# A change to a kernel

A Trainium2 kernel in raw Bass. Each change is traced through the code before it is run; then its result is given, and at the end why.

## The inputs

From the reference program:

~~~python
kernel_name = 'mk_adaln_d1_jaxref_r4_9f3fa3'
~~~

The reference program's inputs, by name, type and shape:

~~~text
L0_attn_x: float32 [1, 4096, 256]
L0_attn_mem: float32 [64, 256]
L0_attn_wq: float32 [256, 256]
L0_attn_wk: float32 [256, 256]
L0_attn_wv: float32 [256, 256]
L0_attn_wo: float32 [256, 256]
L0_attn_w1: float32 [1024, 256]
L0_attn_b1: float32 [1024]
L0_attn_w2: float32 [256, 1024]
L0_attn_b2: float32 [256]
L0_attn_lin1: float32 [256, 256]
L0_attn_lin2: float32 [256, 256]
L0_attn_alpha: float32 []
L0_attn_theta: float32 []
L0_ffn_wg: float32 [64, 256]
L0_ffn_shared_w1: float32 [1536, 256]
L0_ffn_shared_w2: float32 [256, 768]
L0_ffn_expert_w1: float32 [64, 1536, 256]
L0_ffn_expert_w2: float32 [64, 256, 768]
L0_c: float32 [1, 256]
L0_wmod: float32 [256, 1536]
~~~

## The kernel

This version passes the check below. Parts that the changes do not touch are left out, as marked.

~~~python
import math
from contextlib import ExitStack
import concourse.bass as bass
from concourse import mybir
F32 = mybir.dt.float32
F32R = mybir.dt.float32r
BF16 = mybir.dt.bfloat16
I32 = mybir.dt.int32
U32 = mybir.dt.uint32
ALU = mybir.AluOpType
ACT = mybir.ActivationFunctionType
AX = mybir.AxisListType.X
P = 128
D = 256
DC = D // P
HID = 1024
HC = HID // P
HEADS = 4
DH = D // HEADS
MEM = 64
TOKENS = 4096
TILES = TOKENS // P
CH = 512
TPC = CH // P
CHUNKS = TOKENS // CH
# ... lines 26 to 28 left out
FFN = 768
# ... lines 30 to 33 left out
ROW = D + E + 1
# ... lines 35 to 38 left out
def wait_past(engine, sem, value):
    if isinstance(value, int) and value <= 0:
        return
    engine.wait_ge(sem, value)
# ... lines 43 to 45 left out
def flat(a):
    names = "abcd"[:len(a.shape) - 1]
    return a.rearrange(f"p {' '.join(names)} -> p ({' '.join(names)})")
# ... lines 49 to 51 left out
        ins = nc.tensor.matmul(out, a, b, start=first and i == 0, stop=last and i == 2, skip_group_check=True)
# ... lines 53 to 65 left out
def inverse_sqrt(dve, done, calls, y, var, t):
    ops = [
        lambda: dve.tensor_scalar(var, var, EPS, None, ALU.add),
        lambda: dve.tensor_scalar(t.bitcast(I32), var.bitcast(I32), 1, None, ALU.logical_shift_right),
        lambda: dve.tensor_scalar(y.bitcast(I32), t.bitcast(I32), -1.0, float(0x5F3759DF), ALU.mult, ALU.add),
    ] + [
        lambda: dve.tensor_tensor(t, y, y, ALU.mult),
        lambda: dve.scalar_tensor_tensor(out=t, in0=t, scalar=-0.5, in1=var, op0=ALU.mult, op1=ALU.mult),
        lambda: dve.scalar_tensor_tensor(out=y, in0=t, scalar=1.5, in1=y, op0=ALU.add, op1=ALU.mult),
    ] * RSQRT_STEPS
    for k, op in enumerate(ops):
        op().then_inc(done, 1)
        dve.wait_ge(done, calls * RSQRT_OPS + k + 1)
def shared_buffers(nc, ctx, inner):
    def sb(where, name, shape, dt=F32):
        return where.enter_context(nc.sbuf_tensor(name, shape, dt))
    return {
        "mod": sb(ctx, "mod", [P, 6, D]),
        "ident": sb(ctx, "ident", [P, P]),
# ... lines 85 to 87 left out
        "w1T": [sb(inner, f"w1T_{part}", [P, DC, HID], F32R) for part in ("high", "low")],
        "w2T": [sb(inner, f"w2T_{part}", [P, HC, D], F32R) for part in ("high", "low")],
# ... lines 90 to 94 left out
def memory_stage(nc, T, buf, psum, S):
    with ExitStack() as ctx:
        def sb(name, shape, dt=F32):
            return ctx.enter_context(nc.sbuf_tensor("a_" + name, shape, dt))
        def split(name, shape):
            return sb(name + "_high", shape, F32R), sb(name + "_low", shape, F32R)
        w1T, w2T, mod, ident, b1c, b2c = (buf[k] for k in ("w1T", "w2T", "mod", "ident", "b1c", "b2c"))
        wqk = sb("wqk", [P, 2, DC, D])
        wv = split("wv", [P, DC, D])
        woT = sb("woT", [P, DC, D])
        w2n = split("w2n", [P, DC, HID])
        b1row = sb("b1row", [P, HID])
# ... lines 107 to 114 left out
        masks = sb("masks", [P, 4, 2 * P])
        fill = sb("fill", [P, 2, ROW])
        slot_id = sb("slot_id", [P, 2], I32)
        dW1T = sb("dW1T", [P, DC, HID])
        dW2 = sb("dW2", [P, DC, HID])
        dz_sum = sb("dz_sum", [P, HID])
        db = sb("db", [P, HC + DC])
        om, dz, zb, sg = (buf["early"][:, p * HID:(p + 1) * HID] for p in range(4))
        stats = sb("stats", [P, TILES, 6])
        moments = sb("moments", [P, TILES, 2])
        rstd = sb("rstd", [P, TILES])
        half = sb("half", [P, TILES])
        offset = sb("offset", [P, TILES])
        x_in = [sb(f"x_in{p}", [P, D]) for p in range(2)]
        xm = sb("xm", [P, D])
# ... lines 130 to 135 left out
        logit = sb("logit", [P, HEADS, 2 * P])
        peak = sb("peak", [P, HEADS])
# ... lines 138 to 141 left out
        prob = sb("prob", [P, HEADS, 2 * P])
        probT = sb("probT", [P, HEADS, 2, P])
        oT = sb("oT", [P, DC, P])
        swa = sb("swa", [P, D])
# ... lines 146 to 165 stand in the diff
            return nc.tensor.matmul(out, lhsT, rhs, start=first, stop=last, skip_group_check=True)
        LAST = TILES
        w1_again = [flat(t[:]) for t in (prob, probT)]
        w2_again = [flat(logit[:]), zb]
# ... lines 170 to 178 left out
        def known(n, least):
            return not isinstance(n, int) or n >= least
        x_rows = T["x"]
        x_chunks = T["x"].rearrange("(c t p) d -> c p t d", p=P, t=TPC)
# ... lines 183 to 210 stand in the diff
                sp.wait_ge(S("xn"), n) if known(n, 1) else sp.wait_ge(S("xm"), 1)
                sp.dma_start(x_in[p][:], x_rows[bass.ds((n + 1) * P, P), :]).then_inc(S(f"x_in{p}"), 16)
# ... lines 213 to 222 left out
            def clear_slots(i):
                part = bass.ds(i * CLEARED, CLEARED)
                for half, rows in enumerate((P, CAP_B)):
                    sp.dma_start(slots[half * P:half * P + rows, part, :],
# ... lines 227 to 233 stand in the diff
                sp.dma_start(T["out"][TOKENS + half * P:TOKENS + half * P + rows, :], fill[0:rows, half, 0:D])\
                    .then_inc(S("spare_out"), 16)
            clear_slots(0)
            with sp.Fori(1, TILES // 2 - 1) as i:
# ... lines 238 to 245 left out
            for k in range(DC):
                sp.dma_start(w1_again[k], T["w1T"][:, k, :]).then_inc(S("w1_again"), 16)
            sp.wait_ge(S("prob_exp"), LAST + 1)
            sp.wait_ge(S("h"), LAST + 1)
            sp.wait_ge(S("om"), LAST + 1)
            for k in range(DC):
                sp.dma_start(w2_again[k], T["w2n"][:, k, :]).then_inc(S("w2_again"), 16)
            keep_swaT(LAST)
            sp.wait_ge(S("slots_out"), 2 * 16 * E // CLEARED)
            sp.wait_ge(S("spare_out"), 32)
            sp.wait_ge(S("xT_out"), 16 * TILES)
# ... lines 257 to 276 stand in the diff
                pool.affine_select(out=a, in_=a, compare_op=ALU.is_ge, fill=NEG, base=0,
                                   pattern=[[-1, P]], channel_multiplier=1)
                b = masks[:, m, prev * P:(prev + 1) * P]
                pool.affine_select(out=b, in_=b, compare_op=ALU.is_gt, fill=NEG, base=0,
                                   pattern=[[1, P]], channel_multiplier=-1).then_inc(S("banded"), 1)
            pool.wait_ge(S("banded"), 4)
# ... lines 283 to 294 stand in the diff
                    .then_inc(S(name), 1)
            def sums(m):
                pool.wait_ge(S("dz"), 2 * m + 2)
                wait_past(pool, S("dz_sum"), m)
                pool.tensor_tensor(dz_sum[:], dz_sum[:], dz[:], ALU.add).then_inc(S("dz_sum"), 1)
            def body(n, q, pairs):
                pool.wait_ge(S("xm_high"), n + 1)
                wait_past(pool, S("dW_mm"), 4 * n - 8)
                pool.tensor_tensor(xms[q][1][:], xm[:], xms[q][0][:].bitcast(F32), ALU.subtract)\
# ... lines 304 to 310 stand in the diff
                                   ALU.mult).then_inc(S("prob"), 1)
                pool.wait_ge(S("sg"), n + 1)
                wait_past(pool, S("hT_mm"), 2 * n)
                wait_past(pool, S("h_low"), n)
                pool.tensor_tensor(h[:], zb[:], sg[:], ALU.mult).then_inc(S("h"), 1)
                pool.wait_ge(S("om"), n + 1)
                pool.wait_ge(S("h"), n + 1)
                pool.tensor_tensor(om[:], h[:], om[:], ALU.mult).then_inc(S("h_om"), 1)
                pool.wait_ge(S("h_om"), n + 1)
                wait_past(pool, S("dz"), 2 * n)
                pool.tensor_tensor(gp[:], om[:], sg[:], ALU.add).then_inc(S("gp"), 1)
# ... lines 322 to 335 stand in the diff
        @block.scalar
        def _(act):
# ... lines 338 to 345 stand in the diff
                wait_past(act, S("xT_out"), (n - 1) * 16)
                act.copy(flat(xT[:]), bank(6, D)).then_inc(S("xT"), 1)
                wait_past(act, S("z_mm"), 2 * n)
                act.copy(flat(xTs[0][:]), bank(6, D)).then_inc(S("xT_high"), 1)
            def normalise(n, p, loads):
                act.wait_ge(S(f"x_in{p}"), loads * 16)
                m = n - 1
                act.activation(psum[6][:, D:2 * D], x_in[p][:], ACT.Identity, scale=rstd[:, bass.ds(m, 1)],
                               bias=offset[:, bass.ds(m, 1)]).then_inc(S("xn"), 1)
            def error_high(m, pm):
                act.wait_ge(S("e"), m + 1)
                wait_past(act, S("dW_mm"), 4 * m - 4 - 4 * pm)
                act.copy(es[pm][0][:], e[:]).then_inc(S("e_high"), 1)
                act.wait_ge(S("eT_mm"), m + 1)
                wait_past(act, S("dh_mm"), 2 * m)
                act.copy(flat(eT[0][:]), bank(2, D)).then_inc(S("eT_high"), 1)
                wait_past(act, S("swaT_out"), (m - 1) * 16)
# ... lines 363 to 368 stand in the diff
                       .then_inc(S("dz_high"), 1)
            def body(n, q, pairs):
# ... lines 371 to 373 left out
                if not known(n, 1):
                    act.wait_ge(S("kv_zero"), 1)
# ... lines 376 to 381 stand in the diff
                if known(n, 1):
                    error_high(n - 1, 1 - p)
                act.wait_ge(S("xm"), n + 1)
                wait_past(act, S("dW_mm"), 4 * n - 8)
                act.copy(xms[q][0][:], xm[:]).then_inc(S("xm_high"), 1)
# ... lines 387 to 396 left out
                wait_past(act, S("gp"), n)
                act.activation(sg[:], zb[:], ACT.Sigmoid).then_inc(S("sg"), 1)
                act.activation(om[:], zb[:], ACT.Sigmoid, scale=-1.0).then_inc(S("om"), 1)
                if n is not LAST:
# ... lines 401 to 406 stand in the diff
                for g in range(2):
                    act.wait_ge(S("hT_mm"), 2 * n + g + 1)
                    wait_past(act, S("pred_mm"), n)
                    act.copy(flat(hT[0][:, 4 * g:4 * g + 4, :]), bank(3 + g)).then_inc(S("hT_high"), 1)
                if n is not LAST:
                    turned(n + 1)
                if known(n, 1):
# ... lines 414 to 430 stand in the diff
            act.wait_ge(S("rates"), 1)
            for name, pieces in (("w2", w2_again), ("w1", w1_again)):
# ... lines 433 to 435 left out
            for g in range(4):
                if g == 2:
                    for k in range(DC):
                        act.wait_ge(S("w1_new"), k + 1)
                        act.copy(w1T[0][:, k, :], dW1T[:, k, :]).then_inc(S("w_high"), 1)
                act.wait_ge(S("w2T_mm"), g + 1)
                act.copy(flat(w2T[0][:, 2 * g:2 * g + 2, :]), bank(g)).then_inc(S("w_high"), 1)
        @block.vector
# ... lines 444 to 457 stand in the diff
            dve.wait_ge(S("ones"), 1)
# ... lines 459 to 497 stand in the diff
                dve.tensor_tensor(xn, xn, mod[:, 1, :], ALU.mult).then_inc(S("xm_scaled"), 1)
                dve.wait_ge(S("xT_mm"), n)
                dve.wait_ge(S("xm_low"), n)
                dve.wait_ge(S("xm_scaled"), n)
                dve.tensor_tensor(xm[:], xn, mod[:, 0, :], ALU.add).then_inc(S("xm"), 1)
# ... lines 503 to 516 left out
            def grad_z(m):
                dve.wait_ge(S("gp"), m + 1)
                wait_past(dve, S("dz_high"), 2 * m)
                wait_past(dve, S("dz_low"), 2 * m)
                wait_past(dve, S("dz_sum"), m)
                for g in range(2):
                    dve.wait_ge(S("dh_mm"), 2 * m + g + 1)
                    dve.tensor_tensor(dz[:, g * CH:(g + 1) * CH], bank((7, 0)[g]), gp[:, g * CH:(g + 1) * CH],
                                      ALU.mult).then_inc(S("dz"), 1)
# ... lines 526 to 531 left out
            def gather_dW(b, into, banks):
                for j in range(4):
# ... lines 534 to 536 left out
                    dve.tensor_tensor(part, part, bank(banks[j]), ALU.add).then_inc(S("dW"), 1)
            def body(n, q, pairs):
                p = q % 2
                first = not known(n, 1)
                mask = n if not known(n, 2) else 2 + p
                dve.wait_ge(S("qk_high"), n + 1)
                dve.tensor_tensor(flat(qT[1][:]), bank(0, D), flat(qT[0][:]).bitcast(F32), ALU.subtract)
# ... lines 544 to 550 stand in the diff
                    wait_past(dve, S("prob_exp"), n)
                    wait_apart(dve, S("s_mm"), n + 1, S("passed_dve"))
                    ins = dve.tensor_tensor_reduce(
                        out=logit[:, s, :], in0=psum[3 + s // 2][:, (s % 2) * D:(s % 2 + 1) * D], in1=masks[:, mask, :],
                        scale=float(DH) ** -0.5, scalar=-3e38, op0=ALU.add, op1=ALU.max, accum_out=peak[:, s:s + 1])
                    if s % 2:
                        ins.then_inc(S("peak"), 1)
# ... lines 558 to 564 stand in the diff
                    wait_past(dve, S("om"), n)
                    dve.tensor_tensor(zb[:, g * CH:(g + 1) * CH], bank(5 + g), b1row[:, g * CH:(g + 1) * CH], ALU.add)\
                       .then_inc(S("zb"), 1)
                dve.wait_ge(S("prob_exp"), n + 1)
# ... lines 569 to 576 stand in the diff
                    gather_dW(n - 2, dW1T if p else dW2, (1, 2, 3, 4))
                if n is not LAST:
                    modulate(n + 1)
                if not first:
                    grad_z(n - 1)
# ... lines 582 to 587 stand in the diff
                    dve.tensor_tensor(flat(hT[1][:, 4 * g:4 * g + 4, :]), bank(3 + g),
                                      flat(hT[0][:, 4 * g:4 * g + 4, :]).bitcast(F32), ALU.subtract)\
# ... lines 590 to 592 left out
                dve.tensor_copy(flat(oT[:]), bank(5, D)).then_inc(S("oT"), 1)
                if n is not LAST:
# ... lines 595 to 600 stand in the diff
                wait_past(dve, S("e_sum"), n)
                dve.tensor_tensor(e[:], bank(7, D), b2row[:], ALU.add).then_inc(S("pred"), 1)
                dve.wait_ge(S("pred"), n + 1)
                if first:
                    dve.tensor_tensor(e[:], e[:], swa[:], ALU.subtract).then_inc(S("e_raw"), 1)
                    dve.wait_ge(S("e_raw"), 1)
                    dve.memset(e[0:P - MEM, :], 0.0).then_inc(S("e"), 1)
                else:
                    dve.tensor_tensor(e[:], e[:], swa[:], ALU.subtract).then_inc(S("e"), 1)
                dve.wait_ge(S("h_high"), n + 1)
# ... lines 611 to 616 stand in the diff
            dve.tensor_scalar(step[:], theta[:], -1.0, None, ALU.mult).then_inc(S("rates"), 1)
            gather_dW(LAST - 1, dW1T, (3, 4, 5, 6))
# ... lines 619 to 624 left out
            for k in range(DC):
                dve.wait_ge(S("w2_kept"), k + 1)
                dve.scalar_tensor_tensor(out=dW2[:, k, :], in0=dW2[:, k, :], scalar=step[:, 0:1],
                                         in1=w2_again[k], op0=ALU.mult, op1=ALU.add).then_inc(S("w2_new"), 1)
            gather_dW(LAST + 1, dW1T, (5, 6, 7, 0))
            for k in range(DC):
                dve.wait_ge(S("dW"), 4 * LAST + 6 + 2 * k)
                dve.wait_ge(S("w1_kept"), k + 1)
                dve.scalar_tensor_tensor(out=dW1T[:, k, :], in0=dW1T[:, k, :], scalar=step[:, 0:1],
                                         in1=w1_again[k], op0=ALU.mult, op1=ALU.add).then_inc(S("w1_new"), 1)
            dve.wait_ge(S("db_mm"), 1)
            dve.tensor_scalar(db[:], bank(4, HC + DC), step[:, 0:1], None, ALU.mult).then_inc(S("db"), 1)
            dve.wait_ge(S("db"), 1)
            dve.scalar_tensor_tensor(out=b1c[:], in0=b1c[:], scalar=keep[:, 0:1], in1=db[:, 0:HC],
                                     op0=ALU.mult, op1=ALU.add)
            dve.scalar_tensor_tensor(out=b2c[:], in0=b2c[:], scalar=keep[:, 0:1], in1=db[:, HC:HC + DC],
                                     op0=ALU.mult, op1=ALU.add).then_inc(S("b_new"), 1)
# ... lines 642 to 665 stand in the diff
                pe.wait_ge(S("xm"), n + 1)
                wait_past(pe, S("zb"), 2 * n)
                for k in range(DC):
                    ins = turn(psum[6][:, k * P:(k + 1) * P], xm[:, k * P:(k + 1) * P])
# ... lines 670 to 678 left out
            def backward(m):
                pe.wait_ge(S("eT_low"), m + 1)
                if not known(m, 1):
                    pe.wait_ge(S("w2n_low"), 1)
# ... lines 683 to 709 left out
            def gradient(n, q):
# ... lines 711 to 714 left out
                for j in part:
# ... lines 716 to 719 left out
                    else:
                        pe.wait_ge(S("peak"), 2 * n + j - 1)
            def hidden_layer(n, g, ks):
                for k in ks:
                    ins = mm_split(nc, bank(5 + g), cut(xTs, slice(None), k, slice(None)),
                                   cut(w1T, slice(None), k, slice(g * CH, (g + 1) * CH)), k == 0, k == DC - 1)
                if ks[-1] == DC - 1:
                    ins.then_inc(S("z_mm"), 1)
            def body(n, q, pairs):
                first = not known(n, 1)
                if first:
                    pe.wait_ge(S("wqk_in"), 16)
                pe.wait_ge(S("xT"), n + 1)
                wait_past(pe, S("dz"), 2 * n - 2)
                for j in range(4):
                    for k in range(DC):
                        ins = mm(psum[0][:, j * P:(j + 1) * P], wqk[:, j // 2, k, (j % 2) * P:(j % 2 + 1) * P],
                                 xT[:, k, :], k == 0, k == DC - 1)
                ins.then_inc(S("qk_mm"), 1)
# ... lines 739 to 752 stand in the diff
                        for b in range(2):
                            rows = slice(b * DH, (b + 1) * DH)
# ... lines 755 to 762 stand in the diff
                    backward(n - 1)
                pe.wait_ge(S("prob"), n + 1)
# ... lines 765 to 774 left out
                for g in range(2):
                    if known(n, 2):
                        pe.wait_ge(S("dW"), 4 * n - 5 + g)
                    for b in range(4):
                        ins = turn(psum[3 + g][:, b * P:(b + 1) * P], h[:, (4 * g + b) * P:(4 * g + b + 1) * P])
# ... lines 780 to 785 stand in the diff
                for c in range(DC):
                    for t in range(2):
                        for b in range(2):
                            hd = 2 * c + b
                            ins = mm(psum[5][b * DH:(b + 1) * DH, c * P:(c + 1) * P],
                                     v[:, t, hd * DH:(hd + 1) * DH], probT[:, HEAD_AT[hd], t, :], t == 0, t == 1)
# ... lines 792 to 798 stand in the diff
                    ins = mm_split(nc, bank(7, D), cut(hT, slice(None), k, slice(None)),
                                   cut(w2T, slice(None), k, slice(None)), k == 0, k == HC - 1)
# ... lines 801 to 816 left out
            for j in gradient_w1(LAST + 1, (0,), (5, 6, 7, 0)):
                if j < 2:
                    pe.wait_ge(S("dW"), 4 * LAST + j - 1)
                else:
                    pe.wait_ge(S("dz"), 2 * LAST + 2)
            pe.wait_ge(S("dz_sum"), LAST + 1)
            pe.wait_ge(S("e_sum"), LAST + 1)
# ... lines 824 to 836 left out
def token_stage(nc, T, buf, psum, S):
    with ExitStack() as ctx:
        def sb(name, shape, dt=F32):
            return ctx.enter_context(nc.sbuf_tensor("b_" + name, shape, dt))
        def split(name, shape):
            return sb(name + "_high", shape, F32R), sb(name + "_low", shape, F32R)
        w1T, w2T, mod, ident, b1c, b2c = (buf[k] for k in ("w1T", "w2T", "mod", "ident", "b1c", "b2c"))
# ... lines 844 to 847 left out
        before = sb("before", [P, P], BF16)
# ... lines 849 to 857 left out
        om = sb("om", [P, TPC, D])
# ... lines 859 to 862 left out
        stats = sb("stats", [P, TPC, 6])
        moments = sb("moments", [P, TPC, 2])
        rstd = sb("rstd", [P, TPC])
        half = sb("half", [P, TPC])
# ... lines 867 to 886 left out
        def bank(b, n=CH):
            return psum[b][:, 0:n]
        def mm(out, lhsT, rhs, first, last):
            return nc.tensor.matmul(out, lhsT, rhs, start=first, stop=last, skip_group_check=True)
# ... lines 891 to 907 left out
        base = g2
        x_rows = T["x"].rearrange("(c t p) d -> p (c t) d", p=P, t=TPC)
# ... lines 910 to 918 left out
        def _(sp):
# ... lines 920 to 927 left out
            def load(c):
                wait_past(sp, S("x2"), c)
                sp.dma_start(x[:], x_rows[:, tiles(c), :]).then_inc(S("x_in"), 16)
            def store(c):
                sp.wait_ge(S("base"), 2 * c)
# ... lines 933 to 962 left out
        def _(pool):
# ... lines 964 to 967 left out
            pool.affine_select(out=before[:], in_=before[:], compare_op=ALU.is_gt, fill=0.0, base=0,
                               pattern=[[1, P]], channel_multiplier=-1)
# ... lines 970 to 995 left out
        def _(act):
# ... lines 997 to 1008 left out
            def late_shared(c, banks):
                def high(j):
# ... lines 1011 to 1384 left out
def expert_stage(nc, T, buf, psum, S):
    with ExitStack() as ctx:
        def sb(name, shape, dt=F32):
            return ctx.enter_context(nc.sbuf_tensor("c_" + name, shape, dt))
        mod, ident = buf["mod"], buf["ident"]
        w1 = [buf["early"][:, 0:DC * 2 * FFN].rearrange("p (k f) -> p k f", k=DC), sb("w1_1", [P, DC, 2 * FFN])]
# ... lines 1391 to 1399 left out
        def mm(out, lhsT, rhs, first, last):
            return nc.tensor.matmul(out, lhsT, rhs, start=first, stop=last, skip_group_check=True)
# ... lines 1402 to 1553 left out
def kernel(**inputs):
# ... lines 1555 to 1558 left out
    def split(w):
        k, n = w.shape
        return np.ascontiguousarray(w.reshape(k // P, P, n).transpose(1, 0, 2))
# ... lines 1562 to 1588 left out
    T = {k: nc.dram_tensor("in_" + k, v.shape, mybir.dt.from_np(v.dtype), kind="ExternalInput").ap()
         for k, v in arrays.items()}
    T["out"] = nc.dram_tensor("out_rows", (TOKENS + CAP, D), F32, kind="ExternalOutput").ap()
    T["xT"] = nc.dram_tensor("xT_tiles", (TOKENS, D), F32, kind="Internal").ap()
    T["swaT"] = nc.dram_tensor("swaT_tiles", (TOKENS, D), F32, kind="Internal").ap()
    T["slots"] = nc.dram_tensor("slots", (E * CAP, ROW), F32, kind="Internal").ap()
# ... lines 1595 to 1597 left out
~~~

## The check

Each version is built for the chip and then run in the instruction-level simulator with its race detector on. The run must end, and the outputs must be finite and agree with the reference within bounds. A version can fail by a data race, a semaphore race, a deadlock, NaN or inf, wrong values, a read of memory that it has not written, or a refusal by the build. The simulator fills memory that was never written with NaN and refuses most reads of bytes that still belong to an earlier tile.

## Change 1, to the kernel above

~~~diff
--- before.py
+++ after.py
@@ -146,20 +146,23 @@
         swaT = sb("swaT", [P, DC, P])
         h = flat(buf["last_row"][:])[:, 0:HID]
         e_sum = flat(buf["last_row"][:])[:, HID:HID + D]
-        hsp = [split(f"h{p}", [P, HID]) for p in range(2)]
         gp = sb("gp", [P, HID])
         hT = split("hT", [P, HC, P])
         e = sb("e", [P, D])
         es = [split(f"e{p}", [P, D]) for p in range(2)]
         eT = split("eT", [P, DC, P])
+        with ExitStack() as at_first:
+            raw = [at_first.enter_context(nc.sbuf_tensor(f"a_raw{i}", [P, HID], F32))[:] for i in range(8)]
         dzs = [split(f"dz{p}", [P, HID]) for p in range(2)]
-        wmod = [t[:].rearrange("p a b -> p (a b)").rearrange("p (k n) -> p k n", k=DC) for t in (logit, prob)]
-        wmod.append(probT[:].rearrange("p a b c -> p (a b c)").rearrange("p (k n) -> p k n", k=DC))
+        hsp = [split(f"h{p}", [P, HID]) for p in range(2)]
+        dz_raw, h_raw = raw[2:4], raw[6:8]
+        wmod = [a.rearrange("p (k n) -> p k n", k=DC) for a in raw[0:3]]
+        MOD_BANK = (7, 0, 7)
         wv_raw = h[:, 0:DC * D].rearrange("p (k n) -> p k n", k=DC)
-        clamp = h[:, 2 * D:4 * D].rearrange("p (k n) -> p k n", k=2)
+        clamp = raw[0][:, 0:2 * D].rearrange("p (k n) -> p k n", k=2)
         cond_w = e[:].rearrange("p (k n) -> p k n", k=DC)
-        x_pre = [a[:].rearrange("p (t d) -> p t d", t=TPC) for a in (om, gp, dz, dz_sum)]
-        PRE = len(x_pre)
+        x_pre = [a.rearrange("p (t d) -> p t d", t=TPC)
+                 for a in (dz_raw[1], h_raw[0], h_raw[1], dz_sum[:], dz_raw[0], dz_raw[1], dz_raw[0], dz_raw[1])]
         def bank(b, n=CH):
             return psum[b][:, 0:n]
         def mm(out, lhsT, rhs, first, last):
@@ -183,28 +186,27 @@
         block = ctx.enter_context(nc.Block())
         @block.sync
         def _(sp):
+            def load_chunk(c):
+                sp.dma_start(x_pre[c], x_chunks[c]).then_inc(S(f"x_pre{c}"), 16)
+            sp.dma_start(x_in[0][P - MEM:P, :], T["mem"]).then_inc(S("mem_in"), 16)
+            sp.dma_start(wqk[:], T["wqkT"]).then_inc(S("wqk_in"), 16)
             sp.dma_start(cond[:], T["c"]).then_inc(S("cond_in"), 16)
-            sp.dma_start(x_in[0][P - MEM:P, :], T["mem"]).then_inc(S("mem_in"), 16)
+            sp.dma_start(wv_raw, T["wvT"]).then_inc(S("wv_in"), 16)
+            for k in range(DC):
+                sp.dma_start(dW1T[:, k, :], T["w1T"][:, k, :]).then_inc(S(f"w1_in{k}"), 16)
+            sp.dma_start(b1row[:], T["b1row"]).then_inc(S("b1row_in"), 16)
             for j in range(3):
-                sp.dma_start(wmod[j], T["wmod"][:, :, j * CH:(j + 1) * CH]).then_inc(S("wmod_in"), 16)
-            def load_chunks(chunks):
-                for c in chunks:
-                    wait_past(sp, S("stats"), c - PRE + 1)
-                    sp.dma_start(x_pre[c % PRE], x_chunks[c]).then_inc(S(f"x_pre{c}"), 16)
-            load_chunks(range(0, 3))
-            sp.dma_start(wqk[:], T["wqkT"]).then_inc(S("wqk_in"), 16)
-            sp.dma_start(wv_raw, T["wvT"]).then_inc(S("wv_in"), 16)
-            sp.dma_start(dW1T[:], T["w1T"]).then_inc(S("w1_in"), 16)
-            sp.dma_start(b1row[:], T["b1row"]).then_inc(S("b1row_in"), 16)
+                sp.dma_start(wmod[j], T["wmod"][:, :, j * CH:(j + 1) * CH]).then_inc(S(f"wmod_in{j}"), 16)
+            load_chunk(0)
+            sp.dma_start(x_in[1][:], x_rows[0:P, :]).then_inc(S("x_in1"), 16)
             sp.dma_start(dW2[:].rearrange("p k n -> p (k n)"), T["w2T"].rearrange("p k n -> p (k n)"))\
               .then_inc(S("w2T_in"), 16)
             sp.dma_start(b2row[:], T["b2row"]).then_inc(S("b1row_in"), 16)
             sp.dma_start(woT[:], T["woT"]).then_inc(S("wo_in"), 16)
-            sp.dma_start(x_in[1][:], x_rows[0:P, :]).then_inc(S("x_in1"), 16)
-            load_chunks(range(3, 5))
-            sp.wait_ge(S("w_low"), 2)
+            sp.wait_ge(S("w_low"), 3)
             sp.dma_start(dW1T[:], T["w2n"]).then_inc(S("w2n_in"), 16)
-            load_chunks(range(5, CHUNKS))
+            for c in range(1, 4):
+                load_chunk(c)
             for name, into in (("b2c", b2c), ("b1c", b1c), ("alpha", alpha), ("theta", theta)):
                 sp.dma_start(into[:], T[name]).then_inc(S("small_in"), 16)
             def step(n, p):
@@ -227,7 +229,14 @@
                                  fill[0:rows, half, :].unsqueeze(1).to_broadcast([rows, CLEARED, ROW]))\
                         .then_inc(S("slots_out"), 16)
             step(0, 0)
+            sp.wait_ge(S("mod_mm"), 3)
+            load_chunk(4)
+            sp.wait_ge(S("stats"), 1)
+            load_chunk(5)
             step(1, 1)
+            for c in (6, 7):
+                sp.wait_ge(S("stats"), c - 1)
+                load_chunk(c)
             step(2, 0)
             sp.wait_ge(S("fill"), 1)
             for half, rows in enumerate((P, CAP_B)):
@@ -257,20 +266,21 @@
             sp.wait_ge(S("swaT_out"), 16 * TILES)
         @block.gpsimd
         def _(pool):
-            pool.memset(ident[:], 0.0)
+            pool.memset(ident[:], 0.0).then_inc(S("ident_zero"), 1)
+            pool.memset(x_in[0][0:P - MEM, :], 0.0)
+            pool.wait_ge(S("ident_zero"), 1)
+            pool.affine_select(out=ident[:], in_=ident[:], compare_op=ALU.not_equal, fill=1.0, base=0,
+                               pattern=[[-1, P]], channel_multiplier=1).then_inc(S("ident"), 1)
             pool.memset(ones[:], 1.0).then_inc(S("ones"), 1)
-            pool.memset(x_in[0][0:P - MEM, :], 0.0)
+            pool.wait_ge(S("mem_in"), 16)
+            pool.tensor_copy(xm[:], x_in[0][:]).then_inc(S("xm"), 1)
+            pool.memset(masks[:], 0.0).then_inc(S("zeroed"), 1)
             pool.memset(v[:, 1, :], 0.0)
-            pool.memset(e_sum[:], 0.0)
-            pool.memset(fill[:], 0.0)
-            pool.memset(masks[:], 0.0).then_inc(S("zeroed"), 1)
             pool.wait_ge(S("zeroed"), 1)
             for part in kT:
                 ins = pool.tensor_copy(part[:, :, 1, :], masks[:, 0, :].rearrange("p (c t) -> p c t", c=DC))
             ins.then_inc(S("kv_zero"), 1)
             pool.wait_ge(S("kv_zero"), 1)
-            pool.affine_select(out=ident[:], in_=ident[:], compare_op=ALU.not_equal, fill=1.0, base=0,
-                               pattern=[[-1, P]], channel_multiplier=1).then_inc(S("ident"), 1)
             for m, own in ((0, 0), (1, 1), (2, 0), (3, 1)):
                 prev = 1 - own
                 a = masks[:, m, own * P:(own + 1) * P]
@@ -283,12 +293,13 @@
             pool.memset(masks[:, 0, P:2 * P], NEG)
             pool.memset(masks[:, 0, 0:P - MEM], NEG)
             pool.memset(masks[:, 1, 0:P - MEM], NEG).then_inc(S("masks"), 1)
+            pool.memset(e_sum[:], 0.0)
+            pool.memset(fill[:], 0.0).then_inc(S("fill_zero"), 1)
             pool.iota(slot_id[:, 0:1], pattern=[[0, 1]], base=TOKENS, channel_multiplier=1)
             pool.iota(slot_id[:, 1:2], pattern=[[0, 1]], base=TOKENS + P, channel_multiplier=1).then_inc(S("slot_id"), 1)
             pool.wait_ge(S("slot_id"), 1)
+            pool.wait_ge(S("fill_zero"), 1)
             pool.tensor_copy(fill[:, :, D + E:ROW].bitcast(I32), slot_id[:].unsqueeze(2)).then_inc(S("fill"), 1)
-            pool.wait_ge(S("mem_in"), 16)
-            pool.tensor_copy(xm[:], x_in[0][:]).then_inc(S("xm"), 1)
             def weight_low(i, name, raw, pair):
                 pool.wait_ge(S("w_high"), i)
                 pool.tensor_tensor(flat(pair[1][:]), flat(raw[:]), flat(pair[0][:]).bitcast(F32), ALU.subtract)\
@@ -304,7 +315,7 @@
                     .then_inc(S("xm_low"), 1)
                 if known(n, 2):
                     if not known(n, 3):
-                        pool.wait_ge(S("d_zero"), 1)
+                        pool.wait_ge(S("d_zero"), 2)
                     sums(n - 2)
                 pool.wait_ge(S("prec"), n + 1)
                 pool.tensor_tensor(prob[:], prob[:], prec[:].unsqueeze(2).to_broadcast([P, HEADS, 2 * P]),
@@ -322,14 +333,15 @@
                 pool.wait_ge(S("e"), n + 1)
                 wait_past(pool, S("e_sum"), n)
                 pool.tensor_tensor(e_sum[:], e_sum[:], e[:], ALU.add).then_inc(S("e_sum"), 1)
+                if known(n, 1) and not known(n, 2):
+                    pool.wait_ge(S("stats"), 4)
+                    pool.memset(dz_sum[:], 0.0).then_inc(S("d_zero"), 1)
                 if not known(n, 1):
-                    weight_low(4, "w2n_low", dW1T, w2n)
-                    pool.memset(dz_sum[:], 0.0)
-                    pool.wait_ge(S("w2T_low"), 1)
+                    weight_low(5, "w2n_low", dW1T, w2n)
+                    pool.wait_ge(S("w_low"), 4)
                     pool.wait_ge(S("w2n_low"), 1)
                     pool.memset(dW1T[:], 0.0)
                     pool.memset(dW2[:], 0.0).then_inc(S("d_zero"), 1)
-            weight_low(3, "w2T_low", dW2, w2T)
             tiles(pool, body)
             sums(LAST - 1)
             sums(LAST)
@@ -338,8 +350,8 @@
             act.wait_ge(S("cond_in"), 16)
             act.activation(cond_s[:], cond[:], ACT.Sigmoid).then_inc(S("cond_s"), 1)
             def weight_high(name, raw, high):
-                act.wait_ge(S(name + "_in"), 16)
-                act.copy(flat(high[:]), flat(raw)).then_inc(S("w_high"), 1)
+                act.wait_ge(S(name), 16)
+                act.copy(high, raw).then_inc(S("w_high"), 1)
             def turned(n):
                 act.wait_ge(S("xT_mm"), n + 1)
                 wait_past(act, S("qk_mm"), n)
@@ -363,6 +375,10 @@
                 act.copy(flat(swaT[:]), psum[2][:, D:2 * D]).then_inc(S("swaT"), 1)
             def dz_high(m, pm):
                 wait_past(act, S("dW_mm"), 4 * m - 4 * pm)
+                if not known(m, 1):
+                    act.wait_ge(S("mod"), 1)
+                elif not known(m, 2):
+                    act.wait_ge(S("stats"), CHUNKS)
                 for g in range(2):
                     act.wait_ge(S("dz"), 2 * m + g + 1)
                     act.copy(dzs[pm][0][:, g * CH:(g + 1) * CH], dz[:, g * CH:(g + 1) * CH])\
@@ -376,6 +392,9 @@
                 act.copy(flat(qT[0][:]), bank(0, D))
                 act.copy(kT[0][:, :, p, :], psum[0][:, D:2 * D].rearrange("p (c t) -> p c t", c=DC))\
                    .then_inc(S("qk_high"), 1)
+                if not known(n, 1):
+                    for k in range(DC):
+                        weight_high(f"w1_in{k}", dW1T[:, k, :], w1T[0][:, k, :])
                 act.wait_ge(S("v_mm"), n + 1)
                 wait_past(act, S("o_mm"), n)
                 act.copy(v[:, p, :], bank(1, D)).then_inc(S("v"), 1)
@@ -401,6 +420,8 @@
                     if not known(n, 1):
                         act.wait_ge(S("offset"), 1)
                     normalise(n + 1, 1 - p, pairs + 1)
+                if not known(n, 1):
+                    weight_high("w2T_in", flat(dW2[:]), flat(w2T[0][:]))
                 act.wait_ge(S("probT_mm"), 2 * n + 2)
                 wait_past(act, S("o_mm"), n)
                 act.copy(flat(probT[:, 2:4, :, :]), bank(2)).then_inc(S("probT_hi"), 1)
@@ -414,17 +435,19 @@
                     dz_high(n - 1, 1 - p)
                 act.wait_ge(S("h"), n + 1)
                 wait_past(act, S("dW_mm"), 4 * n - 4 - 4 * p)
+                if known(n, 1) and not known(n, 2):
+                    act.wait_ge(S("stats"), 3)
                 act.copy(hsp[p][0][:], h[:]).then_inc(S("h_high"), 1)
                 act.wait_ge(S("swa_mm"), n + 1)
                 wait_past(act, S("eT_mm"), n)
                 wait_past(act, S("e"), n)
                 act.copy(swa[:], psum[7][:, D:2 * D]).then_inc(S("swa"), 1)
                 if not known(n, 1):
-                    weight_high("w2n", dW1T[:], w2n[0])
-            weight_high("wv", wv_raw, wv[0])
-            weight_high("w1", dW1T[:], w1T[0])
+                    weight_high("w2n_in", flat(dW1T[:]), flat(w2n[0][:]))
+                if known(n, 3) and not known(n, 4):
+                    act.wait_ge(S("offset"), 2)
             turned(0)
-            weight_high("w2T", dW2[:], w2T[0])
+            weight_high("wv_in", flat(wv_raw), flat(wv[0][:]))
             tiles(act, body)
             error_high(LAST, 0)
             dz_high(LAST, 0)
@@ -444,14 +467,12 @@
         def _(dve):
             def weight_low(i, raw, pair):
                 dve.wait_ge(S("w_high"), i)
-                dve.tensor_tensor(flat(pair[1][:]), flat(raw), flat(pair[0][:]).bitcast(F32), ALU.subtract)\
-                   .then_inc(S("w_low"), 1)
-            def statistics(chunks):
-                for c in chunks:
-                    dve.wait_ge(S(f"x_pre{c}"), 16)
-                    for t in range(TPC):
-                        ins = dve.bn_stats(stats[:, c * TPC + t, :], x_pre[c % PRE][:, t, :])
-                    ins.then_inc(S("stats"), 1)
+                dve.tensor_tensor(pair[1], raw, pair[0].bitcast(F32), ALU.subtract).then_inc(S("w_low"), 1)
+            def statistics(c):
+                dve.wait_ge(S(f"x_pre{c}"), 16)
+                for t in range(TPC):
+                    ins = dve.bn_stats(stats[:, c * TPC + t, :], x_pre[c][:, t, :])
+                ins.then_inc(S("stats"), 1)
             dve.wait_ge(S("cond_s"), 1)
             dve.tensor_tensor(cond_s[:], cond_s[:], cond[:], ALU.mult).then_inc(S("cond_silu"), 1)
             dve.wait_ge(S("cond_silu"), 1)
@@ -459,39 +480,36 @@
             for k in range(DC):
                 ins = dve.tensor_scalar(cond_w[:, k, :], ones[:], cond_s[:, k:k + 1], None, ALU.mult)
             ins.then_inc(S("cond_w"), 1)
-            statistics(range(0, 3))
-            weight_low(1, wv_raw, wv)
-            dve.wait_ge(S("mod_mm"), 1)
-            for j in range(3):
-                ins = dve.tensor_copy(flat(mod[:, 2 * j:2 * j + 2, :]), bank(j))
-            ins.then_inc(S("mod_copied"), 1)
-            weight_low(2, dW1T[:], w1T)
-            dve.wait_ge(S("mod_copied"), 1)
-            for j in (1, 4):
-                dve.tensor_scalar(mod[:, j, :], mod[:, j, :], 1.0, None, ALU.add)
-            for j, g in enumerate((2, 5)):
-                dve.scalar_tensor_tensor(out=clamp[:, j, :], in0=mod[:, g, :], scalar=-1.0, in1=mod[:, g, :],
-                                         op0=ALU.mult, op1=ALU.max).then_inc(S("clamped"), 1)
-                dve.wait_ge(S("clamped"), 3 * j + 1)
-                dve.tensor_scalar(clamp[:, j, :], clamp[:, j, :], 0.25, None, ALU.max)
-                dve.tensor_scalar(mod[:, g, :], mod[:, g, :], 0.0, 2.0, ALU.is_ge, ALU.mult).then_inc(S("clamped"), 1)
-                dve.wait_ge(S("clamped"), 3 * j + 2)
-                dve.scalar_tensor_tensor(out=mod[:, g, :], in0=mod[:, g, :], scalar=-1.0, in1=clamp[:, j, :],
-                                         op0=ALU.add, op1=ALU.mult).then_inc(S("clamped"), 1)
-            dve.wait_ge(S("clamped"), 6)
-            dve.memset(peak[:], 0.0).then_inc(S("mod"), 1)
-            def deviations():
-                dve.wait_ge(S("stats"), CHUNKS)
-                for t in range(TILES):
+            def modulation(j):
+                dve.wait_ge(S("mod_mm"), j + 1)
+                dve.tensor_copy(flat(mod[:, 2 * j:2 * j + 2, :]), bank(MOD_BANK[j])).then_inc(S("mod_copied"), 1)
+            def scale_of(j):
+                dve.tensor_scalar(mod[:, j, :], mod[:, j, :], 1.0, None, ALU.add).then_inc(S("mod_scale"), 1)
+            def clamps():
+                dve.wait_ge(S("mod_copied"), 3)
+                scale_of(4)
+                for j, g in enumerate((2, 5)):
+                    dve.scalar_tensor_tensor(out=clamp[:, j, :], in0=mod[:, g, :], scalar=-1.0, in1=mod[:, g, :],
+                                             op0=ALU.mult, op1=ALU.max).then_inc(S("clamped"), 1)
+                    dve.wait_ge(S("clamped"), 3 * j + 1)
+                    dve.tensor_scalar(clamp[:, j, :], clamp[:, j, :], 0.25, None, ALU.max)
+                    dve.tensor_scalar(mod[:, g, :], mod[:, g, :], 0.0, 2.0, ALU.is_ge, ALU.mult)\
+                       .then_inc(S("clamped"), 1)
+                    dve.wait_ge(S("clamped"), 3 * j + 2)
+                    dve.scalar_tensor_tensor(out=mod[:, g, :], in0=mod[:, g, :], scalar=-1.0, in1=clamp[:, j, :],
+                                             op0=ALU.add, op1=ALU.mult).then_inc(S("clamped"), 1)
+                dve.wait_ge(S("clamped"), 6)
+                dve.memset(peak[:], 0.0).then_inc(S("mod"), 1)
+            def deviations(call, chunks, seen):
+                cols = slice(chunks[0] * TPC, (chunks[-1] + 1) * TPC)
+                dve.wait_ge(S("stats"), seen)
+                for t in range(cols.start, cols.stop):
                     ins = dve.bn_aggr(moments[:, t, :], stats[:, t, :])
                 ins.then_inc(S("moments"), 1)
-                dve.wait_ge(S("moments"), 1)
-                inverse_sqrt(dve, S("rstd"), 0, rstd[:], moments[:, :, 1], half[:])
-                dve.scalar_tensor_tensor(out=offset[:], in0=moments[:, :, 0], scalar=-1.0, in1=rstd[:],
+                dve.wait_ge(S("moments"), call + 1)
+                inverse_sqrt(dve, S("rstd"), call, rstd[:, cols], moments[:, cols, 1], half[:, cols])
+                dve.scalar_tensor_tensor(out=offset[:, cols], in0=moments[:, cols, 0], scalar=-1.0, in1=rstd[:, cols],
                                          op0=ALU.mult, op1=ALU.mult).then_inc(S("offset"), 1)
-            dve.wait_ge(S("mod"), 1)
-            dve.wait_ge(S("b1row_in"), 32)
-            dve.wait_ge(S("masks"), 1)
             def modulate(n):
                 dve.wait_ge(S("xn"), n)
                 xn = psum[6][:, D:2 * D]
@@ -544,7 +562,9 @@
                 dve.tensor_tensor(kT[1][:, :, p, :], psum[0][:, D:2 * D].rearrange("p (c t) -> p c t", c=DC),
                                   kT[0][:, :, p, :].bitcast(F32), ALU.subtract).then_inc(S("qk"), 1)
                 if first:
-                    statistics(range(3, 4))
+                    for k in range(DC):
+                        weight_low(2 + k, dW1T[:, k, :], (w1T[0][:, k, :], w1T[1][:, k, :]))
+                    dve.wait_ge(S("masks"), 1)
                 else:
                     error_low(n - 1, 1 - p)
                 for s in range(HEADS):
@@ -558,7 +578,7 @@
                 dve.wait_ge(S("peak"), 2 * n + 2)
                 dve.tensor_scalar(npeak[:], peak[:], -1.0, None, ALU.mult).then_inc(S("npeak"), 1)
                 if first:
-                    statistics(range(4, 6))
+                    dve.wait_ge(S("b1row_in"), 32)
                 for g in range(2):
                     dve.wait_ge(S("z_mm"), 2 * n + g + 1)
                     wait_past(dve, S("h"), n)
@@ -569,8 +589,20 @@
                 wait_past(dve, S("prob"), n)
                 dve.reciprocal(prec[:], psums[:]).then_inc(S("prec"), 1)
                 if first:
-                    statistics(range(6, CHUNKS))
-                    deviations()
+                    statistics(0)
+                    deviations(0, (0,), 1)
+                    modulation(0)
+                    dve.wait_ge(S("mod_copied"), 1)
+                    scale_of(1)
+                    dve.wait_ge(S("mod_scale"), 1)
+                elif not known(n, 2):
+                    statistics(3)
+                    statistics(4)
+                elif not known(n, 3):
+                    statistics(6)
+                    statistics(7)
+                elif not known(n, 4):
+                    deviations(1, range(1, CHUNKS), CHUNKS)
                 if known(n, 2):
                     if not known(n, 3):
                         dve.wait_ge(S("d_zero"), 1)
@@ -582,6 +614,10 @@
                 dve.wait_ge(S("probT_mm"), 2 * n + 1)
                 wait_past(dve, S("o_mm"), n)
                 dve.tensor_copy(flat(probT[:, 0:2, :, :]), bank(1)).then_inc(S("probT_lo"), 1)
+                if first:
+                    modulation(1)
+                    modulation(2)
+                    weight_low(4, flat(dW2[:]), (flat(w2T[0][:]), flat(w2T[1][:])))
                 for g in range(2):
                     dve.wait_ge(S("hT_high"), 2 * n + g + 1)
                     wait_past(dve, S("pred_mm"), n)
@@ -595,6 +631,12 @@
                     turned_low(n + 1)
                 if not first:
                     grad_z_low(n - 1, 1 - p)
+                else:
+                    clamps()
+                    statistics(1)
+                    statistics(2)
+                if known(n, 1) and not known(n, 2):
+                    statistics(5)
                 dve.wait_ge(S("swa"), n + 1)
                 wait_past(dve, S("eT_mm"), n)
                 wait_past(dve, S("e_low"), n)
@@ -611,6 +653,7 @@
                 dve.tensor_tensor(hsp[p][1][:], h[:], hsp[p][0][:].bitcast(F32), ALU.subtract)\
                    .then_inc(S("h_low"), 1)
             turned_low(0)
+            weight_low(1, flat(wv_raw), (flat(wv[0][:]), flat(wv[1][:])))
             tiles(dve, body)
             dve.wait_ge(S("small_in"), 64)
             dve.tensor_scalar(keep[:], alpha[:], -1.0, 1.0, ALU.mult, ALU.add)
@@ -642,24 +685,26 @@
             for g in range(4):
                 if g == 2:
                     for k in range(DC):
-                        dve.wait_ge(S("w_high"), 4 + g + k + 1)
+                        dve.wait_ge(S("w_high"), 5 + g + k + 1)
                         dve.wait_ge(S("w1_new"), DC)
                         dve.tensor_tensor(w1T[1][:, k, :], dW1T[:, k, :], w1T[0][:, k, :].bitcast(F32), ALU.subtract)\
                            .then_inc(S("w_low"), 1)
-                dve.wait_ge(S("w_high"), 4 + g + 1 + (DC if g >= 2 else 0))
+                dve.wait_ge(S("w_high"), 5 + g + 1 + (DC if g >= 2 else 0))
                 dve.tensor_tensor(flat(w2T[1][:, 2 * g:2 * g + 2, :]), bank(g),
                                   flat(w2T[0][:, 2 * g:2 * g + 2, :]).bitcast(F32), ALU.subtract).then_inc(S("w_low"), 1)
             dve.wait_ge(S("b_new"), 1)
         @block.tensor
         def _(pe):
-            pe.wait_ge(S("cond_w"), 1)
-            pe.wait_ge(S("wmod_in"), 48)
-            for j in range(3):
-                for k in range(DC):
-                    ins = mm(bank(j), cond_w[:, k, :], wmod[j][:, k, :], k == 0, k == DC - 1)
-            ins.then_inc(S("mod_mm"), 1)
-            pe.wait_ge(S("mod_copied"), 1)
             pe.wait_ge(S("ident"), 1)
+            def modulations(js):
+                pe.wait_ge(S("cond_w"), 1)
+                for j in js:
+                    pe.wait_ge(S(f"wmod_in{j}"), 16)
+                    if j == 2:
+                        pe.wait_ge(S("mod_copied"), 1)
+                    for k in range(DC):
+                        ins = mm(bank(MOD_BANK[j]), cond_w[:, k, :], wmod[j][:, k, :], k == 0, k == DC - 1)
+                    ins.then_inc(S("mod_mm"), 1)
             def turn(out, src):
                 return nc.tensor.transpose(out, src, ident[:])
             def turn_x(n):
@@ -739,14 +784,15 @@
                 wait_past(pe, S("probT_lo"), n)
                 pe.wait_ge(S("xT_low"), n + 1)
                 if first:
-                    pe.wait_ge(S("w_low"), 2)
+                    pe.wait_ge(S("w_low"), 1)
                 for k in range(DC):
                     ins = mm_split(nc, bank(1, D), cut(xTs, slice(None), k, slice(None)),
                                    cut(wv, slice(None), k, slice(None)), k == 0, k == DC - 1)
                 ins.then_inc(S("v_mm"), 1)
                 if not first:
                     turn_error(n - 1)
-                hidden_layer(n, 0, (0,))
+                if not first:
+                    hidden_layer(n, 0, (0,))
                 pe.wait_ge(S("qk"), n + 1)
                 for c in range(DC):
                     for i, (left, right) in enumerate(((0, 0), (0, 1), (1, 0))):
@@ -755,8 +801,14 @@
                             ins = mm(psum[3 + b][:, c * D:(c + 1) * D], qT[left][rows, c, :], kT[right][rows, c, :, :],
                                      i == 0, i == 2)
                 ins.then_inc(S("s_mm"), 1)
-                hidden_layer(n, 0, (1,))
+                if first:
+                    pe.wait_ge(S("w_low"), 3)
+                    hidden_layer(n, 0, (0, 1))
+                else:
+                    hidden_layer(n, 0, (1,))
                 hidden_layer(n, 1, (0, 1))
+                if first:
+                    modulations((0,))
                 if known(n, 2):
                     gradient(n, q)
                 if not first:
@@ -780,6 +832,8 @@
                     ins.then_inc(S("hT_mm"), 1)
                 if n is not LAST:
                     turn_x(n + 1)
+                if first:
+                    modulations((1, 2))
                 pe.wait_ge(S("probT_lo"), n + 1)
                 pe.wait_ge(S("probT_hi"), n + 1)
                 pe.wait_ge(S("v"), n + 1)
@@ -792,7 +846,8 @@
                 ins.then_inc(S("o_mm"), 1)
                 wait_past(pe, S("dz"), 2 * n - 1)
                 if first:
-                    pe.wait_ge(S("w2T_low"), 1)
+                    pe.wait_ge(S("mod_copied"), 3)
+                    pe.wait_ge(S("w_low"), 4)
                 for k in range(HC):
                     if k % 4 == 0:
                         pe.wait_ge(S("hT_low"), 2 * n + k // 4 + 1)
~~~

### Trace

1. Hunks in the diff's order.
 - Buffers: eight `a_raw{i}` [P, HID] are allocated and released, then `dzs` and `hsp` are allocated. `wmod`, `clamp` and, but for `dz_sum`, `x_pre` are views of raw; `MOD_BANK = (7, 0, 7)`.
 - sync start: DMAs reordered; per-piece semaphores `w1_in{k}`, `wmod_in{j}`; chunk 0 loaded early, chunks 1-3 after `w_low` 3.
 - sync steps: chunks 4-7 between the steps, with waits on `mod_mm` and `stats`.
 - gpsimd start: new `ident_zero` and `fill_zero`; the copy into `xm` moves up.
 - gpsimd body: `d_zero` counts to 2; the `dz_sum` memset moves to n=1; `w2T_low` is removed.
 - scalar: weight copies move into body 0; waits on `mod`, `stats` and `offset` are added.
 - vector: modulation, clamps, statistics and deviations are spread over tiles 0-3.
 - tensor: modulations move inside body 0; `w_low` waits become 1, 3 and 4.

2. Raw map. With stack reuse, raw0-3 = dz0_high, dz0_low, dz1_high, dz1_low, and raw4-7 = h0_high, h0_low, h1_high, h1_low. Eight raw tensors cover exactly eight split halves, so no space grows. `wmod` is raw0-2 and `clamp` is raw0. Chunks 0 to 7 lie in raw3, raw6, raw7, dz_sum, raw2, raw3, raw2, raw3. Each chunk is 4·256 = 1024 floats, which fits.

3. Is a chunk overwritten before it is read? Chunk 4 replaces wmod2 after `sp.wait_ge(S("mod_mm"), 3)`. Chunk 5 replaces chunk 0 after `stats` 1. Chunk 6 waits `stats` 5, so chunks 0-4 are read; chunk 7 waits 6, so chunk 5 is read. The `stats` order on vector is 0,1,2 (n=0), 3,4,5 (n=1), 6,7 (n=2), which matches these counts.

4. Do the later owners wait? `dz_high(0)` writes raw0 after `mod` 1, which follows `clamped` 6 and `mod_copied` 3. Tile 1's `h_high` writes raw6 after `stats` 3. `dz_high(1)` writes raw2 after `stats` 8. The low halves raw1, raw3 and raw7 are written after the corresponding scalar copy (`h_low` is printed; the wait in `grad_z_low` is left out). `dz_sum` is zeroed after `stats` 4, and `sums(0)` at n=2 waits `d_zero` 2. All closed on the printed lines.

5. PSUM. Bank 7 takes modulation 0, and modulation 2 waits `mod_copied` 1. Bank 0 takes modulation 1, after tensor has passed `qk` 1, which follows the scalar and vector reads of bank 0. `pe.wait_ge(S("mod_copied"), 3)` precedes the prediction in bank 7 and the next tile's qk in bank 0. No bank pair is left unordered here.

6. Weight counts. `w_high`: wv 1, w1 2 and 3, w2T 4, w2n 5; the tail's base 5 agrees. `w_low`: wv 1, w1 2 and 3, w2T 4. sync reloads `dW1T` after 3, when scalar and vector have both read it. gpsimd zeroes `dW2` after 4 and `dW1T` after `w2n_low` 1. `wv_raw` in `h` is overwritten only after `sg`, which follows `zb`, `z_mm` and `w_low` 3.

7. Deadlock in body 0? scalar's `normalise(1)` waits `offset` 1. vector reaches it after `prec`, with only chunk 0 needed. `modulation(0)` needs `mod_mm` 1, which tensor issues after the hidden layer. vector's `modulation(1)` comes after `modulate(1)` and `probT_lo`, so tensor can reach `turn_x(1)` and `modulations((1, 2))`. tensor then waits `mod_copied` 3 and `w_low` 4; scalar's w2T copy needs only its DMA. No cycle. Load 6 needs `stats` 5 and load 7 needs 6, both produced in tile 1 from chunks loaded before `step(1, 1)`.

8. Does n=3 exist as an integer? `deviations(1, ...)` sits under `not known(n, 4)`, and a register n would skip it. `tiles` is left out. `q % 2` suggests a turn longer than two tiles, which would fit 0-3 unrolled, 28 in a loop and LAST = 32; the printed lines do not settle it. If n=3 is unrolled, normalise(4) reads column 3 from chunk 0, and scalar waits `offset` 2 before column 4.

9. gpsimd start, where waits moved. The old order memset `x_in[0][0:P - MEM, :]` before the `masks` memset with `zeroed`, and `pool.wait_ge(S("zeroed"), 1)` stood before the copy into `xm`. That wait covered the earlier `x_in` memset. The new order is:
 - `pool.memset(ident[:], 0.0).then_inc(S("ident_zero"), 1)`
 - `pool.memset(x_in[0][0:P - MEM, :], 0.0)` with no increment
 - `pool.wait_ge(S("ident_zero"), 1)`
 - the affine_select on `ident`, then the memset of `ones`
 - `pool.wait_ge(S("mem_in"), 16)`
 - `pool.tensor_copy(xm[:], x_in[0][:])`

10. Does any wait show the `x_in` memset done before that copy? `ident_zero` is incremented by the instruction before it. `mem_in` comes from the sync DMA into rows 64-127, unrelated to the memset. The increments of `ident` and `ones` come later and would cover it, but gpsimd waits on neither. `zeroed` is now waited after the copy. So partitions 0-63 are written and then read on one engine with no semaphore between.

11. Could program order suffice? The Trainium skill says consecutive Pool instructions are not a barrier between the Q7 cores, and that completion gates only what waits on the semaphore. It names the hazard for partitions of a different core; here each core reads its own 16 partitions, so the chip may well give right values. The detector is the question. The printed gpsimd code places a wait on its own counter at its dependent pairs: `h` to `om`, `h_om` to `gp`, `dz_sum`, `e_sum`, `banded`, and the new `fill_zero`. That discipline points to a detector that wants a semaphore for a same-engine read after write, and this pair lacks one.

12. Remaining places. The `fill` copy waits `fill_zero`. `v[:, 1]` is covered by `kv_zero`, through scalar. `scale_of(1)` has waits on both sides. The peak memset in `clamps` follows the `npeak` read and precedes tile 1's write in vector's own order, with the later `pred` wait between them. `cond_w` in `e` is last read before `mod_mm` 3, ahead of the first write of `e`.

13. Weighing. The reuse of raw, the banks and the counts close. The open place is the `x_in[0]` memset read by the copy into `xm` with its covering wait moved behind it. It occurs at the very start on every schedule. The unprinted `tiles` is a smaller risk, and same-engine order on gpsimd being accepted is the way to a pass. The forecast is a reported data race there.

Verdict before the run: it fails with a data race (chance of passing: 40 in 100).

### Result

The version failed with a data race.

~~~text
RaceCondition: Single-core race (core 0)
READ(a_x_in0) without proper synchronization with prior op WRITE(a_x_in0) which is Pool instruction #6, but this READ is only synchronized with Pool instructions through #5.
Prior Instruction I-199 :  PL Memset out=[dt.float32@a_x_in0_set:[[256, 64], [1, 256]]] mode=Const constant=0 
Current Instruction I-206 :  PL TensorCopy wait:S[a_mem_in]>=16 out=[dt.float32@a_xm_set:[[256, 128], [1, 256]]] in=[dt.float32@a_x_in0_set:[[256, 128], [1, 256]]]  update:S[a_xm]++1
~~~

## Trying a fix

Step 10 found it: Pool instruction #6 is the a_x_in0 memset, I-199, and the covered #5 is the ident memset that raises ident_zero. The reader I-206 waits only on a_mem_in. The repair puts the x_in[0] memset ahead of that incrementing memset.

~~~diff
--- before.py
+++ after.py
@@ -267,6 +267,6 @@
         @block.gpsimd
         def _(pool):
+            pool.memset(x_in[0][0:P - MEM, :], 0.0)
             pool.memset(ident[:], 0.0).then_inc(S("ident_zero"), 1)
-            pool.memset(x_in[0][0:P - MEM, :], 0.0)
             pool.wait_ge(S("ident_zero"), 1)
             pool.affine_select(out=ident[:], in_=ident[:], compare_op=ALU.not_equal, fill=1.0, base=0,
~~~

After the swap, the wait for ident_zero 1 covers both memsets before the copy into xm, because the increment follows the x_in[0] memset on the same engine. No count, address or DMA changes, so no new cycle arises. The race stopped the run early, so a later fault may remain: whether n=3 is an integer rests on the unprinted tiles. The printed raw reuse, banks and counts close, which makes a pass likely. Chance of passing: 85 in 100.

The patched version passed the check.

The pass confirms that an `ident_zero` increment placed after the `x_in[0]` memset satisfies the detector, and that nothing the check objects to lay behind the first fault; the patched version was not run on a chip. The patch cures the fault. It gives up only the old order of two memsets: the `ident` affine_select now also waits for the `x_in[0]` one. The forecast's doubt about `tiles` concerned left-out lines.

## Why change 1 failed

The rule that the message applies is that a Pool read of bytes written by an earlier Pool instruction needs an explicit drain or a wait which reaches that write: without a drain, an increment on it or on a later Pool compute instruction must be waited for, directly or through another engine's wait and increment. Before the change, `pool.wait_ge(S("zeroed"), 1)`, met by the later `masks` memset, stood ahead of the copy and protected it.

Harm on a chip is unclear. Both operands start at partition 0, so each core that reads zeroed rows zeroed them itself, and the Trainium skill's stale-read hazard concerns partitions that a different core wrote.

The trace in hindsight. Steps 9 and 10 decided it: they name the memset without an increment, the wait that stops one instruction short, and the `zeroed` wait that now follows the copy.

Step 4's "All closed on the printed lines" claims too much, since by its own words the wait in `grad_z_low` is left out.

Step 11 inferred the detector's rule from the printed waiting habit; the message confirms it. Step 8 rested on `tiles`, which is left out. The patched version keeps the raw reuse, the bank moves, the counts and the tile-3 `deviations` unchanged, so steps 2 to 8 and 12 raise nothing that the check objects to. That settles them for the check, not for a chip.

To carry over. When start-up instructions on Pool are reordered, list for each moved read the earlier Pool writes of its bytes, and check that before it there still stands an explicit drain, or a wait that depends, directly or through another engine, on an increment on that write or on a later Pool compute instruction.
